# A change to a kernel

A Trainium2 kernel in raw Bass. Each change is traced through the code before it is run; then its result is given, and at the end why.

## The inputs

The reference program's inputs, by name, type and shape:

~~~text
L0_attn_x: float32 [1, 2048, 256]
L0_attn_Wq: float32 [256, 256]
L0_attn_bq: float32 [256]
L0_attn_Wk: float32 [256, 64]
L0_attn_bk: float32 [64]
L0_attn_Wv: float32 [256, 64]
L0_attn_bv: float32 [64]
L0_attn_Wo: float32 [256, 256]
L0_attn_bo: float32 [256]
L0_attn_alpha: float32 [16]
L0_ffn_w_gate_up: float32 [2048, 256]
L0_ffn_w_proj: float32 [256, 1024]
~~~

## The kernel

This version passes the check below. Parts that the changes do not touch are left out, as marked.

~~~python
import concourse.bass as bass
from concourse import mybir
from contextlib import ExitStack
import numpy as np
T, C = 2048, 256
HEADS, GROUPS, D = 16, 4, 16
RATIO = HEADS // GROUPS
F = 4 * C
BLK = 128
NBLK = T // BLK
CH = 512
NCH = T // CH
BPC = CH // BLK
KV = GROUPS * D
QK = C + KV
QKV = C + 2 * KV
QKH = HEADS + GROUPS
PARTS = 6
SPLIT = PARTS * D
ROWS = SPLIT + 3
HSTR = 100
LAG = 2
PRING = 3
GW = 64
WPIECE = 512
WCOLS = (2 * F // 128) * C + (C // 128) * F
NPIECE = WCOLS // WPIECE
GU_PIECES = (2 * F // 128) * C // WPIECE
BOUND_OK = 40.0
def attention_plan():
    steps = [(c, i, sb) for c in range(NCH) for i in range(RATIO) for sb in range(BPC * (c + 1))]
    plan = [("T", 0, k) for k in range(5)] + [("R", 0)]
    first = {}
    for n, (c, i, sb) in enumerate(steps):
        first.setdefault(c, n)
    for n, (c, i, sb) in enumerate(steps):
        if n == first[c] and c > 0:
            plan.append(("R", c))
        plan.append(("S", n))
        if n >= LAG:
            plan.append(("V", n - LAG))
        if c + 1 < NCH:
            left = first[c + 1] - 1 - n
            if left < 5:
                plan.append(("T", c + 1, 4 - left))
        if c > 0 and n == first[c] + 8:
            plan.append(("O", c - 1))
        if c == NCH - 1 and n in (first[c] + 56, first[c] + 58, first[c] + 60):
            plan.append(("W", (n - first[c] - 56) // 2))
    for n in range(len(steps) - LAG, len(steps)):
        plan.append(("V", n))
    return steps, plan
def layer_kernel(nc, x_d, wq_d, bq_d, wk_d, bk_d, wv_d, bv_d, wo_d, bo_d, alpha_d, wgu_d, wp_d,
                 cos_d, sin_d, out_d):
    f32, bf16, f16, i32 = mybir.dt.float32, mybir.dt.bfloat16, mybir.dt.float16, mybir.dt.int32
    ALU, ACT, AX = mybir.AluOpType, mybir.ActivationFunctionType, mybir.AxisListType
    steps, plan = attention_plan()
    NSTEP = len(steps)
# ... lines 59 to 65 left out
    with ctx:
        def sb(name, shape, dt):
            return ctx.enter_context(nc.sbuf_tensor(name, shape, dt))
        def sem(name):
            return ctx.enter_context(nc.semaphore(name))
# ... lines 71 to 86 left out
        qs = sb("qs", [128, BPC, QKH, HSTR], bf16)
# ... lines 88 to 107 left out
        ones = sb("ones", [128, 1], f32)
# ... lines 109 to 112 left out
        nva = sb("nva", [128, BPC * QKH], f32)
        nvb = sb("nvb", [128, BPC * QKH], f32)
        nvy = sb("nvy", [128, BPC * QKH], f32)
        rstd = sb("rstd", [128, NBLK], f32)
        gsum = sb("gsum", [128, WPIECE // GW], f32)
        gsc = sb("gsc", [128, WPIECE // GW], bf16)
        gthr = sb("gthr", [128, WPIECE // GW], f32)
        gthn = sb("gthn", [128, WPIECE // GW], f32)
        ash = sb("ash", [128, HEADS], f32)
        amax = sb("amax", [128, 1], f32)
        bigf = sb("bigf", [128, 1], i32)
        NHT = F // 128
        HR = 4
        hparts = stacks[:, 0:HR * 3 * CH].rearrange("p (r k t) -> p r k t", r=HR, k=3)
        fr = probs[:, :].rearrange("p (n t) -> p n t", t=CH)
        silu, hbuf, res, sq = fr[:, 0:2, :], fr[:, 2:4, :], fr[:, 4:6, :], fr[:, 6:8, :]
        ssum = fr[:, 8:10, :]
        pp = ctx.enter_context(nc.psum_tensor("pp", [128, 8, 512], f32))
        def pair(slot):
            return pp[:, 2 * slot:2 * slot + 2, :]
        def pair16(slot):
            return pair(slot).rearrange("p b t -> p (b t)").bitcast(bf16)
        def acc(i):
            return pp[:, 6 + i % 2, :]
# ... lines 137 to 140 left out
        dve_step = sem("dve_step")
# ... lines 142 to 156 left out
        values_done = sem("values_done")
# ... lines 158 to 162 left out
        w_cast = sem("w_cast")
        w_quant = sem("w_quant")
        w_turned, w_turned_out = sem("w_turned"), sem("w_turned_out")
        rm_scores, rm_done = sem("rm_scores"), sem("rm_done")
        rm_turned, rm_turned_out = sem("rm_turned"), sem("rm_turned_out")
        rm_step, rm_written = sem("rm_step"), sem("rm_written")
        big_ready = sem("big_ready")
        gate_psum, up_psum = sem("gate_psum"), sem("up_psum")
        silu_ready, h_ready, h1_ready, res_ready, h2_ready, h3_ready = (
            sem(n) for n in ("silu_ready", "h_ready", "h1_ready", "res_ready", "h2_ready", "h3_ready"))
        sq_ready, ssum_ready, ss_psum = sem("sq_ready"), sem("ssum_ready"), sem("ss_psum")
        down_done = sem("down_done")
        final_ready = sem("final_ready")
        out_done = sem("out_done")
        block = ctx.enter_context(nc.Block())
        ring = []
        users = []
        s_no = t_no = o_no = w_no = 0
# ... lines 181 to 193 left out
        SLOT = {u: k % 3 for k, (u, _) in enumerate(users)}
        FREED = {u: (users[k - 3][1] if k >= 3 else None) for k, (u, _) in enumerate(users)}
        MASKED = {}
        for n, (c, i, s) in enumerate(steps):
            if s >= BPC * c:
                MASKED[n] = len(MASKED) * 2 + 2
        LASTV = {}
        for n, (c, i, s) in enumerate(steps):
            LASTV[(c, i)] = n
        NT = 5
        def offset(n):
            c, _, s = steps[n]
            return max(0, (s - BPC * c) * BLK)
        @block.sync
        def _(sp):
            for c in range(NCH):
                sp.dma_start(x[:, BPC * c:BPC * (c + 1), :], x_v[:, BPC * c:BPC * (c + 1), :]).then_inc(x_in[c], 16)
            for u in range(2):
                for t in range(2):
                    i = 2 * t + u
                    sp.dma_start(wo[64 * u:64 * u + 64, t, :],
                                 wo_d.rearrange("(g i d) n -> i g d n", i=RATIO, d=D)[i]).then_inc(wo_in, 16)
            def load_weights(k):
                if k < GU_PIECES:
                    src = wgu_v[:, 2 * k:2 * k + 2, :]
                    dst = w32[:, :].rearrange("p (r c) -> p r c", c=C)
                else:
                    j = k - GU_PIECES
                    src = wp_v[:, j // 2, (j % 2) * WPIECE:(j % 2 + 1) * WPIECE]
                    dst = w32[:, :]
                sp.dma_start(dst, src).then_inc(w_in, 16)
            load_weights(0)
            for c in range(NCH):
                for i in range(RATIO):
                    k = RATIO * (c - 1) + i + 1
                    if 1 <= k < NPIECE:
                        sp.wait_ge(w_cast, k)
                        load_weights(k)
                    sp.wait_ge(acc_out, RATIO * c + i + 1)
                    if i == 0 and c:
                        sp.wait_ge(o_psum, c)
                    half = slice(64 * (i % 2), 64 * (i % 2) + 64)
                    sp.dma_start(ynum[half, i // 2, :], yraw[0:128:2, i % 2, :]).then_inc(y_in[i % 2], 16)
                    sp.dma_start(yden[half, i // 2, :], yraw[1:128:2, i % 2, :]).then_inc(y_in[i % 2], 16)
            for c in range(NCH):
                sp.wait_ge(final_ready, c + 1)
                sp.dma_start(out_v[:, BPC * c:BPC * (c + 1), :], x[:, BPC * c:BPC * (c + 1), :]).then_inc(out_done, 16)
            sp.wait_ge(out_done, 16 * NCH)
        @block.gpsimd
        def _(pool):
            steps_done = [0]
            def link(ins):
                steps_done[0] += 1
                ins.then_inc(pool_step, 1)
                pool.wait_ge(pool_step, steps_done[0])
            link(nc.gpsimd.memset(identf[:], 0.0))
            link(nc.gpsimd.affine_select(out=identf[:], in_=identf[:], compare_op=ALU.not_equal, fill=1.0, base=0,
# ... lines 251 to 256 left out
            nc.gpsimd.memset(qs[:, :, HEADS:QKH, SPLIT:ROWS], 1.0)
            nc.gpsimd.memset(vst[:, :, :, 1:2 * D:2], 1.0).then_inc(const_ready, 1)
            for c in range(NCH):
                pool.wait_ge(rstd_ready, 1 if c == 0 else 2)
                for b in range(BPC * c, BPC * (c + 1)):
                    nc.gpsimd.tensor_scalar(xn[:, b, :], x[:, b, :], rstd[:, b:b + 1], nmr[:, b:b + 1],
                                            ALU.mult, ALU.add).then_inc(xn_ready, 1)
            pool.wait_ge(small_in, 16 * 7)
            for c in range(NCH):
                pool.wait_ge(qkv_ready, BPC * (c + 1))
                nc.gpsimd.tensor_tensor(
                    vst[:, BPC * c:BPC * (c + 1), :, 0:2 * D:2],
                    qkv_v[:, BPC * c:BPC * (c + 1), QK:QKV].rearrange("p n (g d) -> p n g d", g=GROUPS),
                    bqkv[:, None, QK:QKV].broadcast_to([128, BPC, KV]).rearrange("p n (g d) -> p n g d", g=GROUPS),
                    ALU.add).then_inc(v_ready, 1)
            for c in range(NCH):
                cols = slice(CH * c, CH * (c + 1))
                pool.wait_ge(xh_ready, CH // (2 * BLK) * (c + 1))
                nc.gpsimd.tensor_tensor(xl[:, :, cols], xT[:, :, cols], xh[:, :, cols], ALU.subtract).then_inc(xl_ready, 1)
            for n, (c, i, s) in enumerate(steps):
                if n in MASKED:
                    off = offset(n)
                    for p in range(2):
                        pool.wait_ge(probs_ready, 2 * n + p + 1)
                        v = probs_v[:, n % PRING, 2 * p:2 * p + 2, off:off + BLK]
                        nc.gpsimd.affine_select(out=v, in_=v, compare_op=ALU.is_ge, fill=0.0, base=0,
                                                pattern=[[0, 2], [1, BLK]], channel_multiplier=-1).then_inc(masked, 1)
                if s == BPC * c + BPC - 1 and i == 0:
                    nc.gpsimd.tensor_tensor(x[:, BPC * c:BPC * (c + 1), :], x[:, BPC * c:BPC * (c + 1), :],
                                            bo[:, None, :].broadcast_to([128, BPC, C]), ALU.add).then_inc(xbo_ready, 1)
            for n in range(NCH * NHT):
                c, ht = divmod(n, NHT)
                pool.wait_ge(res_ready, n + 1)
                if n >= HR:
                    pool.wait_ge(down_done, n - HR + 1)
                else:
                    pool.wait_ge(values_done, NSTEP)
                nc.gpsimd.tensor_copy(hparts[:, n % HR, 1, :], res[:, n % 2, :]).then_inc(h2_ready, 1)
                pool.wait_ge(sq_ready, n + 1)
                if ht == 0:
                    if c >= 2:
                        pool.wait_ge(ss_psum, c - 1)
                    nc.gpsimd.tensor_copy(ssum[:, c % 2, :], sq[:, n % 2, :]).then_inc(ssum_ready, 1)
                else:
                    pool.wait_ge(ssum_ready, n)
                    nc.gpsimd.tensor_tensor(ssum[:, c % 2, :], ssum[:, c % 2, :], sq[:, n % 2, :],
                                            ALU.add).then_inc(ssum_ready, 1)
        @block.scalar
        def _(act):
            act.dma_start(wqkv[:, :, 0:C], wq_d.rearrange("(a p) n -> p a n", p=128)).then_inc(wqkv_in, 16)
            act.dma_start(wqkv[:, :, C:QK], wk_d.rearrange("(a p) n -> p a n", p=128)).then_inc(wqkv_in, 16)
            act.dma_start(wqkv[:, :, QK:QKV], wv_d.rearrange("(a p) n -> p a n", p=128)).then_inc(wqkv_in, 16)
            for dst, src, w in ((bqkv[:, 0:C], bq_d, C), (bqkv[:, C:QK], bk_d, KV), (bqkv[:, QK:QKV], bv_d, KV),
                                (bo[:, :], bo_d, C), (alpha[:, :], alpha_d, HEADS)):
                act.dma_start(dst, src[None, :].broadcast_to([128, w])).then_inc(small_in, 16)
            act.dma_start(cost[:, :, :], cos_v).then_inc(small_in, 16)
            act.dma_start(sint[:, :, :], sin_v).then_inc(small_in, 16)
            def x_turned(pb):
                act.wait_ge(xT_psum, pb + 1)
                src = pp[:, pb % 2, :].rearrange("p (a t) -> p a t", a=2)
                cols = slice(2 * BLK * pb, 2 * BLK * (pb + 1))
                nc.scalar.copy(xT[:, :, cols], src).then_inc(xT_ready, 1)
                nc.scalar.copy(xh[:, :, cols], src).then_inc(xh_ready, 1)
            x_turned(0)
            for pb in range(NBLK // 2):
                if pb + 1 < NBLK // 2:
                    x_turned(pb + 1)
                for b in (2 * pb, 2 * pb + 1):
                    act.wait_ge(qkv_psum, b + 1)
                    nc.scalar.copy(qkv_v[:, b, :], pp[:, 2 + b % 4, 0:QKV]).then_inc(qkv_ready, 1)
            for n in range(NSTEP):
                off = offset(n)
                if n >= PRING:
                    act.wait_ge(values_done, n - PRING + 1)
                for p in range(2):
                    act.wait_ge(scores_ready, 2 * n + p + 1)
                    nc.scalar.activation(probs_v[:, n % PRING, 2 * p:2 * p + 2, off:CH],
                                         pair(SLOT[("S", n, p)])[:, :, off:CH], ACT.Exp).then_inc(probs_ready, 1)
            act.wait_ge(values_done, NSTEP)
            for n in range(NCH * NHT + 1):
                if n < NCH * NHT:
                    act.wait_ge(gate_psum, n + 1)
                    if n >= 2:
                        act.wait_ge(h_ready, n - 1)
                    nc.scalar.activation(silu[:, n % 2, :], pp[:, 2 * (n % 2), :], ACT.Silu).then_inc(silu_ready, 1)
                m = n - 1
                if m >= 0:
                    act.wait_ge(h_ready, m + 1)
                    if m >= HR:
                        act.wait_ge(down_done, m - HR + 1)
                    nc.scalar.copy(hparts[:, m % HR, 0, :], hbuf[:, m % 2, :]).then_inc(h1_ready, 1)
                    if m >= 2:
                        act.wait_ge(ssum_ready, m - 1)
                    nc.scalar.activation(sq[:, m % 2, :], hbuf[:, m % 2, :], ACT.Square).then_inc(sq_ready, 1)
        @block.vector
        def _(dve):
            count = [0]
            def link(ins):
                count[0] += 1
                ins.then_inc(dve_step, 1)
                dve.wait_ge(dve_step, count[0])
            def rsqrt(y, v, a, b):
                link(nc.vector.tensor_single_scalar(b.bitcast(i32), v.bitcast(i32), 1, ALU.logical_shift_right))
                link(nc.vector.tensor_scalar(y.bitcast(i32), b.bitcast(i32), -1.0, float(0x5f3759df), ALU.mult, ALU.add))
                for _ in range(3):
                    link(nc.vector.tensor_tensor(a, y, y, ALU.mult))
                    link(nc.vector.scalar_tensor_tensor(out=b, in0=a, scalar=-0.5, in1=v, op0=ALU.mult, op1=ALU.mult))
                    link(nc.vector.scalar_tensor_tensor(out=y, in0=b, scalar=1.5, in1=y, op0=ALU.add, op1=ALU.mult))
            def statistics(b0, b1):
                for c in range(b0 // BPC, b1 // BPC):
                    dve.wait_ge(x_in[c], 16)
                    for b in range(BPC * c, BPC * (c + 1)):
                        ins = nc.vector.bn_stats(stats[:, b, :], x[:, b, :])
                link(ins)
                for b in range(b0, b1):
                    ins = nc.vector.bn_aggr(mv[:, b, :], stats[:, b, :])
                link(ins)
                link(nc.vector.tensor_scalar(n2[:, b0:b1], mv[:, b0:b1, 1], 1e-5, None, ALU.add))
                rsqrt(rstd[:, b0:b1], n2[:, b0:b1], nva[:, b0:b1], nvb[:, b0:b1])
                nc.vector.scalar_tensor_tensor(out=nmr[:, b0:b1], in0=mv[:, b0:b1, 0], scalar=-1.0, in1=rstd[:, b0:b1],
                                               op0=ALU.mult, op1=ALU.mult).then_inc(rstd_ready, 1)
            def guard():
                link(nc.vector.scalar_tensor_tensor(out=ash[:, :], in0=alpha[:, :], scalar=-1.0, in1=alpha[:, :],
                                                    op0=ALU.mult, op1=ALU.min))
                link(nc.vector.tensor_reduce(amax[:, :], ash[:, :], AX.X, ALU.min))
                nc.vector.tensor_scalar(bigf[:, :], amax[:, :], -BOUND_OK, None, ALU.is_lt).then_inc(big_ready, 1)
                for tb in range(BPC):
                    d = [qs[:, tb, 0:HEADS, SPLIT + k] for k in range(3)]
                    link(nc.vector.tensor_copy(d[0], ash[:, :]))
                    link(nc.vector.tensor_tensor(nva[:, 0:HEADS], ash[:, :], d[0], ALU.subtract))
                    link(nc.vector.tensor_copy(d[1], nva[:, 0:HEADS]))
                    link(nc.vector.tensor_tensor(d[2], nva[:, 0:HEADS], d[1], ALU.subtract))
            NH = BPC * QKH
            def heads(t):
                return t[:, :].rearrange("p (n h d) -> p n h d", n=BPC, d=D)
            def flat(t):
                return t[:, :].rearrange("p (h d) -> p h d", d=D)
            def rope_a(c):
                dve.wait_ge(qkv_ready, BPC * (c + 1))
                ra_n = ra[:, :].rearrange("p (n c) -> p n c", n=BPC)
                link(nc.vector.tensor_tensor(ra_n, qkv_v[:, BPC * c:BPC * (c + 1), 0:QK],
                                             bqkv[:, None, 0:QK].broadcast_to([128, BPC, QK]), ALU.add))
                link(nc.vector.tensor_tensor(rb[:, :], ra[:, :], ra[:, :], ALU.mult))
                link(nc.vector.tensor_reduce(n2[:, 0:NH], flat(rb), AX.X, ALU.add))
                link(nc.vector.tensor_scalar(nvy[:, :], n2[:, :], 1e-30, None, ALU.max))
                root = rb[:, 0:NH]
                rsqrt(root, nvy[:, :], nva[:, :], nvb[:, :])
                link(nc.vector.tensor_tensor(nva[:, :], n2[:, :], root, ALU.mult))
                link(nc.vector.tensor_scalar(nvb[:, :], nva[:, :], 1e-6, None, ALU.add))
                link(nc.vector.reciprocal(n2[:, :], nvb[:, :]))
                n2q = n2[:, :].rearrange("p (n h) -> p n h", n=BPC)[:, :, 0:HEADS]
                link(nc.vector.tensor_tensor(n2q, n2q, alpha[:, None, :].broadcast_to([128, BPC, HEADS]), ALU.mult))
                link(nc.vector.tensor_tensor(flat(ra), flat(ra), n2[:, :, None].broadcast_to([128, NH, D]), ALU.mult))
            def rope_b(c):
                b0 = BPC * c
                for tb in range(BPC):
                    sw = heads(ra)[:, tb].rearrange("p h (e o) -> p h e o", o=2)[:, :, :, ::-1]
                    ins = nc.vector.tensor_tensor(
                        heads(rb)[:, tb].rearrange("p h (e o) -> p h e o", o=2), sw,
                        sint[:, b0 + tb, :].rearrange("p (e o) -> p e o", o=2)[:, None, :, :].broadcast_to([128, QKH, D // 2, 2]),
                        ALU.mult)
                link(ins)
                link(nc.vector.tensor_tensor(heads(ra), heads(ra),
                                             cost[:, b0:b0 + BPC, None, :].broadcast_to([128, BPC, QKH, D]), ALU.mult))
                link(nc.vector.tensor_tensor(ra[:, :], ra[:, :], rb[:, :], ALU.add))
            def rope_c(c):
                if c:
                    dve.wait_ge(turned, NT * c)
                def slots(h0, h1, first, last, stride=1):
                    s = qs[:, :, h0:h1, 0:SPLIT].rearrange("p n h (s d) -> p n h s d", d=D)
                    return [s[:, :, :, k, :] for k in range(first, last + 1, stride)]
                val, rest = heads(ra), heads(rb)
                q, k = slice(0, HEADS), slice(HEADS, QKH)
                q1, q2, q3 = slots(0, HEADS, 0, 2), slots(0, HEADS, 3, 4), slots(0, HEADS, 5, 5)
                k1, k2, k3 = slots(HEADS, QKH, 1, 5, 2), slots(HEADS, QKH, 2, 4, 2), slots(HEADS, QKH, 0, 0)
                nc.vector.tensor_copy(q1[0], val[:, :, q, :])
                link(nc.vector.tensor_copy(k1[0], val[:, :, k, :]))
                nc.vector.tensor_tensor(rest[:, :, q, :], val[:, :, q, :], q1[0], ALU.subtract)
                link(nc.vector.tensor_tensor(rest[:, :, k, :], val[:, :, k, :], k1[0], ALU.subtract))
                nc.vector.tensor_copy(q2[0], rest[:, :, q, :])
                link(nc.vector.tensor_copy(k2[0], rest[:, :, k, :]))
                nc.vector.tensor_tensor(q3[0], rest[:, :, q, :], q2[0], ALU.subtract)
                nc.vector.tensor_tensor(k3[0], rest[:, :, k, :], k2[0], ALU.subtract)
                for d, s in ((q1[1], q1[0]), (q1[2], q1[0]), (q2[1], q2[0]), (k1[1], k1[0]), (k1[2], k1[0]), (k2[1], k2[0])):
                    ins = nc.vector.tensor_copy(d, s)
                ins.then_inc(stack_ready, 1)
            def turn_out(c, k, src):
                if k == 0:
                    return nc.vector.tensor_copy(
                        kst[0:ROWS, :, CH * c:CH * (c + 1)].rearrange("p g (n t) -> p n g t", n=BPC),
                        src[0:ROWS, :].rearrange("p (n g t) -> p n g t", n=BPC, g=GROUPS))
                tb = k - 1
                return nc.vector.tensor_copy(qst[0:ROWS, c % 2, :, BLK * tb:BLK * (tb + 1)],
                                             src[0:ROWS, :].rearrange("p (h t) -> p h t", h=HEADS))
            def quantise(k):
                G = WPIECE // GW
                dve.wait_ge(w_in, 16 * (k + 1))
                if k:
                    dve.wait_ge(w_quant, k)
                def g3(t):
                    return t.rearrange("p (g w) -> p g w", w=GW)
                nc.vector.tensor_copy(wb[:, :], w32[:, :]).then_inc(w_cast, 1)
                dve.wait_ge(w_cast, k + 1)
                link(nc.vector.tensor_reduce(gsum[:, :], g3(wb[:, :]), AX.X, ALU.add, apply_absolute_value=True))
                link(nc.vector.tensor_scalar(gsc[:, :], gsum[:, :], 1.0 / GW, None, ALU.mult))
                link(nc.vector.tensor_scalar(gsc[:, :], gsc[:, :], 1e-8, None, ALU.max))
                link(nc.vector.tensor_scalar(gthr[:, :], gsc[:, :], 257.0 / 512.0, None, ALU.mult))
                link(nc.vector.tensor_scalar(gthn[:, :], gthr[:, :], -1.0, None, ALU.mult))
                nc.vector.tensor_tensor(g3(wpos[:, :]), g3(wb[:, :]), gthr[:, :, None].broadcast_to([128, G, GW]), ALU.is_gt)
                link(nc.vector.tensor_tensor(g3(wneg[:, :]), g3(wb[:, :]), gthn[:, :, None].broadcast_to([128, G, GW]), ALU.is_lt))
                link(nc.vector.tensor_tensor(wpos[:, :], wpos[:, :], wneg[:, :], ALU.subtract))
                link(nc.vector.tensor_tensor(g3(wpos[:, :]), g3(wpos[:, :]), gsc[:, :, None].broadcast_to([128, G, GW]), ALU.mult))
                link(nc.vector.tensor_tensor(wneg[:, :], wpos[:, :], wb[:, :], ALU.subtract))
                nc.vector.tensor_tensor(wq[:, WPIECE * k:WPIECE * (k + 1)], wb[:, :], wneg[:, :], ALU.add).then_inc(w_quant, 1)
            def normalise(c):
                for k in range(2):
                    dve.wait_ge(y_in[k], 64 * (c + 1))
                link(nc.vector.reciprocal(yden[:, :, :], yden[:, :, :]))
                nc.vector.tensor_tensor(ynum[:, :, :], ynum[:, :, :], yden[:, :, :], ALU.mult).then_inc(y_ready, 1)
            def row_maxima(c):
                links = [2 if c == tb == 0 else 3 for tb in range(BPC)]
# ... lines 478 to 482 left out
                with nc.vector.Fori(0, GROUPS) as g:
                    with nc.vector.Fori(0, RATIO) as i:
                        for tb in range(BPC):
# ... lines 486 to 489 left out
                            def then(ins):
                                ins.then_inc(rm_step, 1)
                                dve.wait_ge(rm_step, done.pop(0))
                            dve.wait_ge(rm_scores, g * (RATIO * BPC) + i * BPC + (base + tb + 1))
                            then(nc.vector.tensor_tensor(rb[:, 0:BLK], s[:, width - BLK:width], upneg[:, :], ALU.add))
                            then(nc.vector.tensor_reduce(m[:, 0:1], rb[:, 0:BLK], AX.X, ALU.max, negate=True))
                            if width > BLK:
                                then(nc.vector.tensor_reduce(m[:, 1:2], s[:, 0:width - BLK], AX.X, ALU.max, negate=True))
                                nc.vector.tensor_tensor(m[:, 0:1], m[:, 0:1], m[:, 1:2], ALU.min).then_inc(rm_done, 1)
                            else:
                                nc.vector.tensor_copy(m[:, 2:3], m[:, 0:1]).then_inc(rm_done, 1)
                            dve.wait_ge(rm_done, g * (RATIO * BPC) + i * BPC + (base + tb + 1))
                            then(nc.vector.tensor_copy(parts[:, 0:1], m[:, 0:1]))
                            then(nc.vector.tensor_tensor(m[:, 1:2], m[:, 0:1], parts[:, 0:1], ALU.subtract))
                            then(nc.vector.tensor_copy(parts[:, 1:2], m[:, 1:2]))
                            then(nc.vector.tensor_tensor(parts[:, 2:3], m[:, 1:2], parts[:, 1:2], ALU.subtract))
                            nc.vector.tensor_copy(qs[:, tb, bass.ds(g * RATIO + i, 1), SPLIT:ROWS],
                                                  parts[:, None, :]).then_inc(rm_written, 1)
                            dve.wait_ge(rm_written, g * (RATIO * BPC) + i * BPC + (base + tb + 1))
                for tb in range(BPC):
                    dve.wait_ge(rm_turned, BPC * c + tb + 1)
                    turn_out(c, tb + 1, pair16(2)).then_inc(rm_turned_out, 1)
            def final(c):
                dve.wait_ge(ss_psum, c + 1)
                msq, inv, a, b = n2[:, 0:BPC], nvy[:, 0:BPC], nva[:, 0:BPC], nvb[:, 0:BPC]
                link(nc.vector.tensor_scalar(msq, pp[:, 4:4 + BPC, C], 1.0 / F, float(np.finfo(np.float32).eps),
                                             ALU.mult, ALU.add))
                rsqrt(inv, msq, a, b)
                for tb in range(BPC):
                    xb = x[:, BPC * c + tb, :]
                    ins = nc.vector.scalar_tensor_tensor(out=xb, in0=pp[:, 4 + tb, 0:C], scalar=inv[:, tb:tb + 1],
                                                         in1=xb, op0=ALU.mult, op1=ALU.add)
                ins.then_inc(final_ready, 1)
            statistics(0, BPC)
            statistics(BPC, NBLK)
            dve.wait_ge(small_in, 16 * 7)
            guard()
# ... lines 527 to 532 left out
            for e in plan:
# ... lines 534 to 539 left out
                    turn_out(c, k, pair16(SLOT[e])).then_inc(turned_out, 1)
                elif e[0] == "R":
                    c = e[1]
                    with nc.vector.If(big > 0):
                        row_maxima(c)
                elif e[0] == "S":
                    c, i, s = steps[e[1]]
                    if i == 0 and s == 0:
                        if c + 1 < NCH:
                            rope_a(c + 1)
                        if c:
                            quantise(RATIO * (c - 1))
                elif e[0] == "O":
                    c = e[1]
                    dve.wait_ge(xbo_ready, c + 1)
                    dve.wait_ge(o_psum, c + 1)
                    rows = x[:, BPC * c:BPC * (c + 1), :]
                    nc.vector.tensor_tensor(rows, pair(SLOT[e]).rearrange("p b (n c) -> p (b n) c", c=C), rows,
                                            ALU.add).then_inc(o_out, 1)
                elif e[0] == "W":
                    u = e[1]
# ... lines 561 to 567 left out
                elif e[0] == "V":
# ... lines 569 to 572 left out
                    if n == LASTV[(c, i)]:
                        dve.wait_ge(values_done, n + 1)
                        p = RATIO * c + i
                        if p >= 2:
                            dve.wait_ge(y_in[i % 2], 32 * (p // 2))
                        nc.vector.tensor_copy(yraw[:, i % 2, :], acc(i)).then_inc(acc_out, 1)
                        if c + 1 < NCH and i == 0:
                            rope_b(c + 1)
                        if c + 1 < NCH and i == 1:
                            rope_c(c + 1)
                        if c and i < RATIO - 1:
                            quantise(RATIO * (c - 1) + i + 1)
            normalise(NCH - 1)
            dve.wait_ge(o_psum, NCH)
            dve.wait_ge(xbo_ready, NCH)
            rows = x[:, BPC * (NCH - 1):NBLK, :]
            nc.vector.tensor_tensor(rows, pair(2).rearrange("p b (n c) -> p (b n) c", c=C), rows,
                                    ALU.add).then_inc(o_out, 1)
            N = NCH * NHT
            for n in range(N + 2):
                if n < N:
                    dve.wait_ge(silu_ready, n + 1)
                    dve.wait_ge(up_psum, n + 1)
                    if n >= 2:
                        dve.wait_ge(sq_ready, n - 1)
                        dve.wait_ge(res_ready, n - 1)
                    nc.vector.tensor_tensor(hbuf[:, n % 2, :], silu[:, n % 2, :], pp[:, 2 * (n % 2) + 1, :],
                                            ALU.mult).then_inc(h_ready, 1)
                if 1 <= n <= N:
                    m = n - 1
                    dve.wait_ge(h1_ready, m + 1)
                    if m >= 2:
                        dve.wait_ge(h3_ready, m - 1)
                    nc.vector.tensor_tensor(res[:, m % 2, :], hbuf[:, m % 2, :], hparts[:, m % HR, 0, :],
                                            ALU.subtract).then_inc(res_ready, 1)
                if n >= 2:
                    m = n - 2
                    dve.wait_ge(h2_ready, m + 1)
                    nc.vector.tensor_tensor(hparts[:, m % HR, 2, :], res[:, m % 2, :], hparts[:, m % HR, 1, :],
                                            ALU.subtract).then_inc(h3_ready, 1)
                if n >= NHT + 2 and (n - 2) % NHT == 0:
                    final((n - 2) // NHT - 1)
            final(NCH - 1)
        @block.tensor
        def _(pe):
            mm = nc.tensor.matmul
            def x_turn(pb):
                if pb >= 2:
                    pe.wait_ge(xh_ready, pb - 1)
                pe.wait_ge(xn_ready, 2 * pb + 2)
                for a in range(2):
                    for b in range(2):
                        ins = nc.tensor.transpose(pp[:, pb % 2, (2 * a + b) * BLK:(2 * a + b + 1) * BLK],
                                                  xn[:, 2 * pb + b, 128 * a:128 * (a + 1)], identf[:, :])
                ins.then_inc(xT_psum, 1)
            pe.wait_ge(const_ready, 1)
            x_turn(0)
            pe.wait_ge(wqkv_in, 48)
            for pb in range(NBLK // 2):
                if pb + 1 < NBLK // 2:
                    x_turn(pb + 1)
                pe.wait_ge(xT_ready, pb + 1)
                for b in (2 * pb, 2 * pb + 1):
                    if b >= 4:
                        pe.wait_ge(qkv_ready, b - 3)
                    for a in range(2):
                        ins = mm(pp[:, 2 + b % 4, 0:QKV], xT[:, a, BLK * b:BLK * (b + 1)], wqkv[:, a, :],
# ... lines 640 to 648 left out
            def row_scores(c):
                base = c * HEADS * BPC
                with nc.tensor.Fori(0, GROUPS) as g:
                    with nc.tensor.Fori(0, RATIO) as i:
                        for tb in range(BPC):
                            width = CH * c + BLK * (tb + 1)
                            pe.wait_ge(rm_done, g * (RATIO * BPC) + i * BPC + (base + tb))
                            for k in range(0, width, 512):
                                w = min(512, width - k)
                                ins = mm(pp[:, k // 512, 0:w],
                                         stacks[0:SPLIT, bass.ds((g * RATIO + i) * CH + ((c % 2) * HEADS * CH + BLK * tb), BLK)],
                                         stacks[0:SPLIT, bass.ds(g * T + (2 * HEADS * CH + k), w)],
                                         start=True, stop=True)
                            ins.then_inc(rm_scores, 1)
                pe.wait_ge(rm_written, base + HEADS * BPC)
                for tb in range(BPC):
                    if tb:
# ... lines 666 to 668 left out
            def out_projection(c, dst):
                pe.wait_ge(wo_in, 64)
                pe.wait_ge(y_ready, c + 1)
                for tb in range(BPC):
                    for t in range(2):
                        ins = mm(dst[:, tb // 2, C * (tb % 2):C * (tb % 2 + 1)], ynum[:, t, BLK * tb:BLK * (tb + 1)],
                                 wo[:, t, :], start=t == 0, stop=t == 1)
                ins.then_inc(o_psum, 1)
            pe.wait_ge(xh_ready, NBLK // 2)
            pe.wait_ge(qkv_ready, NBLK)
            for e in plan:
                kind = e[0]
# ... lines 681 to 708 left out
                elif kind == "V":
# ... lines 710 to 712 left out
                    if s == 0:
                        if i == 0:
                            pe.wait_ge(v_ready, c + 1)
                        if RATIO * c + i >= 2:
                            pe.wait_ge(acc_out, RATIO * c + i - 1)
                    if n in MASKED:
                        pe.wait_ge(masked, MASKED[n])
                    else:
                        pe.wait_ge(probs_ready, 2 * n + 2)
                    for g in range(GROUPS):
                        ins = mm(acc(i)[32 * g:32 * g + 32, off:CH], vst[:, s, g, :], probs_v[:, n % PRING, g, off:CH],
                                 start=s == 0, stop=n == LASTV[(c, i)])
                    ins.then_inc(values_done, 1)
                elif kind == "O":
                    out_projection(e[1], pair(SLOT[e]))
                elif kind == "W":
                    u = e[1]
                    pe.wait_ge(w_quant, NPIECE)
                    dst = pair16(SLOT[e])
                    for k in range(16):
# ... lines 733 to 737 left out
                            col = 2 * F // 128 * C + dt * F + 128 * ht
                        ins = nc.tensor.transpose(dst[:, 128 * k:128 * (k + 1)], wq[:, col:col + 128], identb[:, :])
                    ins.then_inc(w_turned, 1)
            pe.wait_ge(probs_ready, 2 * NSTEP)
            pe.wait_ge(w_turned_out, 3)
            pe.wait_ge(xl_ready, NCH)
            def gate_up(n):
                c, ht = divmod(n, NHT)
                if n >= 2:
                    pe.wait_ge(h_ready, n - 1)
                for half, done in ((0, gate_psum), (1, up_psum)):
                    k = 0
                    for a in range(2):
                        for part in (xh, xl):
                            ins = mm(pp[:, 2 * (n % 2) + half, :], wguT[:, a, F * half + 128 * ht:F * half + 128 * (ht + 1)],
                                     part[:, a, CH * c:CH * (c + 1)], start=k == 0, stop=k == 3)
                            k += 1
                    ins.then_inc(done, 1)
            def down(n):
                c, ht = divmod(n, NHT)
                if n == 0:
                    pe.wait_ge(acc_out, RATIO * NCH)
                    pe.wait_ge(o_out, NCH)
                elif ht == 0:
                    pe.wait_ge(final_ready, c)
                for ready in (h1_ready, h2_ready, h3_ready):
                    pe.wait_ge(ready, n + 1)
                for tb in range(BPC):
                    for k in range(3):
                        ins = mm(pp[:, 4 + tb, 0:C], hparts[:, n % HR, k, BLK * tb:BLK * (tb + 1)], wpT[:, ht, :],
                                 start=ht == 0 and k == 0, stop=ht == NHT - 1 and k == 2)
                ins.then_inc(down_done, 1)
                if ht == NHT - 1:
                    pe.wait_ge(ssum_ready, n + 1)
                    for tb in range(BPC):
                        ins = mm(pp[:, 4 + tb, C:C + 1], ssum[:, c % 2, BLK * tb:BLK * (tb + 1)], ones[:, :],
                                 start=True, stop=True)
                    ins.then_inc(ss_psum, 1)
            for n in range(NCH * NHT + LAG):
                if n < NCH * NHT:
                    gate_up(n)
                if n == 1:
                    out_projection(NCH - 1, pair(2))
                if n >= LAG:
                    down(n - LAG)
_INS = ["x", "Wq", "bq", "Wk", "bk", "Wv", "bv", "Wo", "bo", "alpha"]
def _rope_tables(np):
    f32 = np.float32
    inv = f32(1) / np.power(f32(10000), np.arange(0, D, 2, dtype=f32) / f32(D))
    freq = np.arange(T, dtype=f32)[:, None] * inv[None, :]
    cos, sin = np.cos(freq).astype(f32), np.sin(freq).astype(f32)
    return np.repeat(cos, 2, axis=1), np.stack([-sin, sin], axis=-1).reshape(T, D)
def kernel(**inputs):
# ... lines 791 to 798 left out
    for name, a in [(n, inputs[n]) for n in names] + [("cos", cos), ("sin", sin)]:
        a = _np.ascontiguousarray(a)
        arrays[f"in_{name}_dram"] = a
        args.append(nc.dram_tensor(f"in_{name}_dram", a.shape, _mybir.dt.from_np(a.dtype), kind="ExternalInput").ap())
    out = nc.dram_tensor("out_0_dram", (1, T, C), _mybir.dt.float32, kind="ExternalOutput").ap()
# ... lines 804 to 807 left out
~~~

## The check

Each version is built for the chip and then run in the instruction-level simulator with its race detector on. The run must end, and the outputs must be finite and agree with the reference within bounds. A version can fail by a data race, a semaphore race, a deadlock, NaN or inf, wrong values, a read of memory that it has not written, or a refusal by the build. The simulator fills memory that was never written with NaN and refuses most reads of bytes that still belong to an earlier tile.

## Change 1, to the kernel above

~~~diff
--- before.py
+++ after.py
@@ -26,7 +26,9 @@
 WCOLS = (2 * F // 128) * C + (C // 128) * F
 NPIECE = WCOLS // WPIECE
 GU_PIECES = (2 * F // 128) * C // WPIECE
+PIECE_PASS = [(2, 0), (2, 1), (2, 2)] + [(3, 0)] * 2 + [(3, 1)] * 2 + [(3, 2)] * 2 + [(3, 3)] * 3
 BOUND_OK = 40.0
+TURN_AHEAD = [[1], []] + [[2, 3]] + [[p + 1] for p in range(3, NBLK // 2 - 1)] + [[]]
 def attention_plan():
     steps = [(c, i, sb) for c in range(NCH) for i in range(RATIO) for sb in range(BPC * (c + 1))]
     plan = [("T", 0, k) for k in range(5)] + [("R", 0)]
@@ -122,11 +124,11 @@
         amax = sb("amax", [128, 1], f32)
         bigf = sb("bigf", [128, 1], i32)
         NHT = F // 128
-        HR = 4
+        HR = 6
+        DLAG = 4
         hparts = stacks[:, 0:HR * 3 * CH].rearrange("p (r k t) -> p r k t", r=HR, k=3)
         fr = probs[:, :].rearrange("p (n t) -> p n t", t=CH)
-        silu, hbuf, res, sq = fr[:, 0:2, :], fr[:, 2:4, :], fr[:, 4:6, :], fr[:, 6:8, :]
-        ssum = fr[:, 8:10, :]
+        silu, hbuf, res, sq, ssum = fr[:, 0:2, :], fr[:, 2:5, :], fr[:, 5:8, :], fr[:, 8:10, :], fr[:, 10:12, :]
         pp = ctx.enter_context(nc.psum_tensor("pp", [128, 8, 512], f32))
         def pair(slot):
             return pp[:, 2 * slot:2 * slot + 2, :]
@@ -201,6 +203,9 @@
         for n, (c, i, s) in enumerate(steps):
             LASTV[(c, i)] = n
         NT = 5
+        PIECES = {(c, i): [] for c in range(NCH) for i in range(RATIO)}
+        for k in range(NPIECE):
+            PIECES[PIECE_PASS[k]].append(k)
         def offset(n):
             c, _, s = steps[n]
             return max(0, (s - BPC * c) * BLK)
@@ -225,10 +230,10 @@
             load_weights(0)
             for c in range(NCH):
                 for i in range(RATIO):
-                    k = RATIO * (c - 1) + i + 1
-                    if 1 <= k < NPIECE:
-                        sp.wait_ge(w_cast, k)
-                        load_weights(k)
+                    for k in PIECES[(c, i)]:
+                        if k + 1 < NPIECE:
+                            sp.wait_ge(w_cast, k + 1)
+                            load_weights(k + 1)
                     sp.wait_ge(acc_out, RATIO * c + i + 1)
                     if i == 0 and c:
                         sp.wait_ge(o_psum, c)
@@ -286,12 +291,6 @@
                                             bo[:, None, :].broadcast_to([128, BPC, C]), ALU.add).then_inc(xbo_ready, 1)
             for n in range(NCH * NHT):
                 c, ht = divmod(n, NHT)
-                pool.wait_ge(res_ready, n + 1)
-                if n >= HR:
-                    pool.wait_ge(down_done, n - HR + 1)
-                else:
-                    pool.wait_ge(values_done, NSTEP)
-                nc.gpsimd.tensor_copy(hparts[:, n % HR, 1, :], res[:, n % 2, :]).then_inc(h2_ready, 1)
                 pool.wait_ge(sq_ready, n + 1)
                 if ht == 0:
                     if c >= 2:
@@ -319,8 +318,8 @@
                 nc.scalar.copy(xh[:, :, cols], src).then_inc(xh_ready, 1)
             x_turned(0)
             for pb in range(NBLK // 2):
-                if pb + 1 < NBLK // 2:
-                    x_turned(pb + 1)
+                for p in TURN_AHEAD[pb]:
+                    x_turned(p)
                 for b in (2 * pb, 2 * pb + 1):
                     act.wait_ge(qkv_psum, b + 1)
                     nc.scalar.copy(qkv_v[:, b, :], pp[:, 2 + b % 4, 0:QKV]).then_inc(qkv_ready, 1)
@@ -333,21 +332,26 @@
                     nc.scalar.activation(probs_v[:, n % PRING, 2 * p:2 * p + 2, off:CH],
                                          pair(SLOT[("S", n, p)])[:, :, off:CH], ACT.Exp).then_inc(probs_ready, 1)
             act.wait_ge(values_done, NSTEP)
-            for n in range(NCH * NHT + 1):
-                if n < NCH * NHT:
+            N = NCH * NHT
+            for n in range(N + 2):
+                if n < N:
                     act.wait_ge(gate_psum, n + 1)
                     if n >= 2:
                         act.wait_ge(h_ready, n - 1)
                     nc.scalar.activation(silu[:, n % 2, :], pp[:, 2 * (n % 2), :], ACT.Silu).then_inc(silu_ready, 1)
-                m = n - 1
-                if m >= 0:
+                if 1 <= n <= N:
+                    m = n - 1
                     act.wait_ge(h_ready, m + 1)
                     if m >= HR:
                         act.wait_ge(down_done, m - HR + 1)
-                    nc.scalar.copy(hparts[:, m % HR, 0, :], hbuf[:, m % 2, :]).then_inc(h1_ready, 1)
+                    nc.scalar.copy(hparts[:, m % HR, 0, :], hbuf[:, m % 3, :]).then_inc(h1_ready, 1)
                     if m >= 2:
                         act.wait_ge(ssum_ready, m - 1)
-                    nc.scalar.activation(sq[:, m % 2, :], hbuf[:, m % 2, :], ACT.Square).then_inc(sq_ready, 1)
+                    nc.scalar.activation(sq[:, m % 2, :], hbuf[:, m % 3, :], ACT.Square).then_inc(sq_ready, 1)
+                if n >= 2:
+                    m = n - 2
+                    act.wait_ge(res_ready, m + 1)
+                    nc.scalar.copy(hparts[:, m % HR, 1, :], res[:, m % 3, :]).then_inc(h2_ready, 1)
         @block.vector
         def _(dve):
             count = [0]
@@ -380,12 +384,14 @@
                                                     op0=ALU.mult, op1=ALU.min))
                 link(nc.vector.tensor_reduce(amax[:, :], ash[:, :], AX.X, ALU.min))
                 nc.vector.tensor_scalar(bigf[:, :], amax[:, :], -BOUND_OK, None, ALU.is_lt).then_inc(big_ready, 1)
-                for tb in range(BPC):
-                    d = [qs[:, tb, 0:HEADS, SPLIT + k] for k in range(3)]
-                    link(nc.vector.tensor_copy(d[0], ash[:, :]))
-                    link(nc.vector.tensor_tensor(nva[:, 0:HEADS], ash[:, :], d[0], ALU.subtract))
-                    link(nc.vector.tensor_copy(d[1], nva[:, 0:HEADS]))
-                    link(nc.vector.tensor_tensor(d[2], nva[:, 0:HEADS], d[1], ALU.subtract))
+                nc.vector.memset(gsum[:, :], 0.0).then_inc(rm_done, 1)
+                d = [qs[:, :, 0:HEADS, SPLIT + k] for k in range(3)]
+                rest = nva[:, 0:BPC * HEADS].rearrange("p (n h) -> p n h", n=BPC)
+                full = ash[:, None, :].broadcast_to([128, BPC, HEADS])
+                link(nc.vector.tensor_copy(d[0], full))
+                link(nc.vector.tensor_tensor(rest, full, d[0], ALU.subtract))
+                link(nc.vector.tensor_copy(d[1], rest))
+                link(nc.vector.tensor_tensor(d[2], rest, d[1], ALU.subtract))
             NH = BPC * QKH
             def heads(t):
                 return t[:, :].rearrange("p (n h d) -> p n h d", n=BPC, d=D)
@@ -498,7 +504,7 @@
                                 nc.vector.tensor_tensor(m[:, 0:1], m[:, 0:1], m[:, 1:2], ALU.min).then_inc(rm_done, 1)
                             else:
                                 nc.vector.tensor_copy(m[:, 2:3], m[:, 0:1]).then_inc(rm_done, 1)
-                            dve.wait_ge(rm_done, g * (RATIO * BPC) + i * BPC + (base + tb + 1))
+                            dve.wait_ge(rm_done, g * (RATIO * BPC) + i * BPC + (base + tb + 2))
                             then(nc.vector.tensor_copy(parts[:, 0:1], m[:, 0:1]))
                             then(nc.vector.tensor_tensor(m[:, 1:2], m[:, 0:1], parts[:, 0:1], ALU.subtract))
                             then(nc.vector.tensor_copy(parts[:, 1:2], m[:, 1:2]))
@@ -509,15 +515,17 @@
                 for tb in range(BPC):
                     dve.wait_ge(rm_turned, BPC * c + tb + 1)
                     turn_out(c, tb + 1, pair16(2)).then_inc(rm_turned_out, 1)
-            def final(c):
+            def inverse_rms(c):
                 dve.wait_ge(ss_psum, c + 1)
                 msq, inv, a, b = n2[:, 0:BPC], nvy[:, 0:BPC], nva[:, 0:BPC], nvb[:, 0:BPC]
                 link(nc.vector.tensor_scalar(msq, pp[:, 4:4 + BPC, C], 1.0 / F, float(np.finfo(np.float32).eps),
                                              ALU.mult, ALU.add))
                 rsqrt(inv, msq, a, b)
+            def final(c):
+                dve.wait_ge(down_done, NHT * (c + 1))
                 for tb in range(BPC):
                     xb = x[:, BPC * c + tb, :]
-                    ins = nc.vector.scalar_tensor_tensor(out=xb, in0=pp[:, 4 + tb, 0:C], scalar=inv[:, tb:tb + 1],
+                    ins = nc.vector.scalar_tensor_tensor(out=xb, in0=pp[:, 4 + tb, 0:C], scalar=nvy[:, tb:tb + 1],
                                                          in1=xb, op0=ALU.mult, op1=ALU.add)
                 ins.then_inc(final_ready, 1)
             statistics(0, BPC)
@@ -543,12 +551,8 @@
                     with nc.vector.If(big > 0):
                         row_maxima(c)
                 elif e[0] == "S":
-                    c, i, s = steps[e[1]]
-                    if i == 0 and s == 0:
-                        if c + 1 < NCH:
-                            rope_a(c + 1)
-                        if c:
-                            quantise(RATIO * (c - 1))
+                    if e[1] == 0:
+                        rope_a(1)
                 elif e[0] == "O":
                     c = e[1]
                     dve.wait_ge(xbo_ready, c + 1)
@@ -580,8 +584,10 @@
                             rope_b(c + 1)
                         if c + 1 < NCH and i == 1:
                             rope_c(c + 1)
-                        if c and i < RATIO - 1:
-                            quantise(RATIO * (c - 1) + i + 1)
+                        if i == RATIO - 1 and c + 2 < NCH:
+                            rope_a(c + 2)
+                        for k in PIECES.get((c, i + 1) if i < RATIO - 1 else (c + 1, 0), []):
+                            quantise(k)
             normalise(NCH - 1)
             dve.wait_ge(o_psum, NCH)
             dve.wait_ge(xbo_ready, NCH)
@@ -589,29 +595,31 @@
             nc.vector.tensor_tensor(rows, pair(2).rearrange("p b (n c) -> p (b n) c", c=C), rows,
                                     ALU.add).then_inc(o_out, 1)
             N = NCH * NHT
-            for n in range(N + 2):
+            for n in range(N + 3):
                 if n < N:
                     dve.wait_ge(silu_ready, n + 1)
                     dve.wait_ge(up_psum, n + 1)
-                    if n >= 2:
-                        dve.wait_ge(sq_ready, n - 1)
-                        dve.wait_ge(res_ready, n - 1)
-                    nc.vector.tensor_tensor(hbuf[:, n % 2, :], silu[:, n % 2, :], pp[:, 2 * (n % 2) + 1, :],
+                    if n >= 3:
+                        dve.wait_ge(sq_ready, n - 2)
+                        dve.wait_ge(res_ready, n - 2)
+                    nc.vector.tensor_tensor(hbuf[:, n % 3, :], silu[:, n % 2, :], pp[:, 2 * (n % 2) + 1, :],
                                             ALU.mult).then_inc(h_ready, 1)
                 if 1 <= n <= N:
                     m = n - 1
                     dve.wait_ge(h1_ready, m + 1)
-                    if m >= 2:
-                        dve.wait_ge(h3_ready, m - 1)
-                    nc.vector.tensor_tensor(res[:, m % 2, :], hbuf[:, m % 2, :], hparts[:, m % HR, 0, :],
+                    if m >= 3:
+                        dve.wait_ge(h3_ready, m - 2)
+                    nc.vector.tensor_tensor(res[:, m % 3, :], hbuf[:, m % 3, :], hparts[:, m % HR, 0, :],
                                             ALU.subtract).then_inc(res_ready, 1)
-                if n >= 2:
-                    m = n - 2
+                if n >= 3:
+                    m = n - 3
                     dve.wait_ge(h2_ready, m + 1)
-                    nc.vector.tensor_tensor(hparts[:, m % HR, 2, :], res[:, m % 2, :], hparts[:, m % HR, 1, :],
+                    nc.vector.tensor_tensor(hparts[:, m % HR, 2, :], res[:, m % 3, :], hparts[:, m % HR, 1, :],
                                             ALU.subtract).then_inc(h3_ready, 1)
-                if n >= NHT + 2 and (n - 2) % NHT == 0:
-                    final((n - 2) // NHT - 1)
+                if n % NHT == 2 and n > NHT:
+                    inverse_rms(n // NHT - 1)
+                if n % NHT == 3 and n > NHT:
+                    final(n // NHT - 1)
             final(NCH - 1)
         @block.tensor
         def _(pe):
@@ -629,8 +637,8 @@
             x_turn(0)
             pe.wait_ge(wqkv_in, 48)
             for pb in range(NBLK // 2):
-                if pb + 1 < NBLK // 2:
-                    x_turn(pb + 1)
+                for p in TURN_AHEAD[pb]:
+                    x_turn(p)
                 pe.wait_ge(xT_ready, pb + 1)
                 for b in (2 * pb, 2 * pb + 1):
                     if b >= 4:
@@ -652,7 +660,7 @@
                     with nc.tensor.Fori(0, RATIO) as i:
                         for tb in range(BPC):
                             width = CH * c + BLK * (tb + 1)
-                            pe.wait_ge(rm_done, g * (RATIO * BPC) + i * BPC + (base + tb))
+                            pe.wait_ge(rm_done, g * (RATIO * BPC) + i * BPC + (base + tb + 1))
                             for k in range(0, width, 512):
                                 w = min(512, width - k)
                                 ins = mm(pp[:, k // 512, 0:w],
@@ -767,19 +775,21 @@
                         ins = mm(pp[:, 4 + tb, 0:C], hparts[:, n % HR, k, BLK * tb:BLK * (tb + 1)], wpT[:, ht, :],
                                  start=ht == 0 and k == 0, stop=ht == NHT - 1 and k == 2)
                 ins.then_inc(down_done, 1)
-                if ht == NHT - 1:
-                    pe.wait_ge(ssum_ready, n + 1)
-                    for tb in range(BPC):
-                        ins = mm(pp[:, 4 + tb, C:C + 1], ssum[:, c % 2, BLK * tb:BLK * (tb + 1)], ones[:, :],
-                                 start=True, stop=True)
-                    ins.then_inc(ss_psum, 1)
-            for n in range(NCH * NHT + LAG):
+            def sum_squares(c):
+                pe.wait_ge(ssum_ready, NHT * (c + 1))
+                for tb in range(BPC):
+                    ins = mm(pp[:, 4 + tb, C:C + 1], ssum[:, c % 2, BLK * tb:BLK * (tb + 1)], ones[:, :],
+                             start=False, stop=True, skip_group_check=True)
+                ins.then_inc(ss_psum, 1)
+            for n in range(NCH * NHT + DLAG):
                 if n < NCH * NHT:
                     gate_up(n)
                 if n == 1:
                     out_projection(NCH - 1, pair(2))
-                if n >= LAG:
-                    down(n - LAG)
+                if n % NHT == 2 and n > NHT:
+                    sum_squares(n // NHT - 1)
+                if n >= DLAG:
+                    down(n - DLAG)
 _INS = ["x", "Wq", "bq", "Wk", "bk", "Wv", "bv", "Wo", "bo", "alpha"]
 def _rope_tables(np):
     f32 = np.float32
~~~

### Trace

1. The diff, in order.
   - `PIECE_PASS`, `TURN_AHEAD`: new schedules for weight pieces and x transposes.
   - `HR` goes 4→6 and `DLAG = 4` is added. `hbuf` and `res` get three tiles; `silu`, `sq` and `ssum` keep two.
   - SP: weight loads follow `PIECES`.
   - Pool: the `h2` copy and its waits go. ACT: the `h2` copy arrives one trip later.
   - `guard`: batched over blocks, plus a `gsum` memset that increments `rm_done`. The `rm_done` thresholds rise by 1.
   - `final` splits into `inverse_rms` and `final`.
   - `rope_a` and `quantise` move to pass ends.
   - PE: `TURN_AHEAD`, `sum_squares` with `start=False`, and `down` lagging by 4.

2. Constants. `NPIECE` = (16·256 + 2·1024)/512 = 12, and `PIECE_PASS` has 3+2+2+2+3 = 12 entries. `TURN_AHEAD` is [1], [], [2,3], [4], [5], [6], [7], []: eight entries covering 1 to 7 once each. `fr` now reaches tile 12; `probs_v` indexes `PRING`·4 = 12 tiles of `CH`. `hparts` takes 6·3·512 = 9216 columns of `stacks`, whose key part begins at 2·16·512 = 16384. All fit.

3. x transposes. At pb=2, PE runs `x_turn(2)` (bank 0, needs `xh_ready` 1) and `x_turn(3)` (bank 1, needs 2). ACT supplied both values with `x_turned(0)` and `x_turned(1)` before its trip 1. PE at pb=1 needs `xT_ready` 2, also supplied. At pb=3, `x_turn(4)` needs `xh_ready` 3, from ACT's pb=2. The last, `x_turn(7)` at pb=6, needs 6, supplied by ACT's `x_turned(5)` at pb=4. Both engines use one order, so no cycle arises.

4. `guard` and `rm_done`. The memset brings `rm_done` to 1, so PE's first `row_scores` wait (1) passes. DVE's first increment makes 2, its own threshold and PE's next. For c=1 the base 64 gives PE 65, which is 1+64. `rest` takes 64 of `nva`'s 80 columns, and the `full` broadcast matches `d[k]`. The four linked operations remain chained. `gsum` is next written in `quantise`, after many linked waits on this strict FIFO engine. Consistent.

5. Can SP and DVE block each other over weights? Piece 0 is loaded up front and quantised at the end of pass (1,3). SP at (2,0) waits `w_cast` 1 and loads piece 1, which DVE needs at the end of (2,0). For the pair 3,4 at the end of (2,3), `acc_out` 12 is incremented before `quantise`, so SP passes (2,3), enters (3,0), sees `w_cast` 4 and loads piece 4. At the end of (3,0), piece 6 needs SP past `o_psum` 3; PE's `O` for chunk 2 is at step 8 of a 16-step pass, earlier in plan. At the end of (3,2), pieces 9, 10 and 11 resolve likewise. `W` starts at step 56 and that pass end falls at step 49. No deadlock there.

6. `rope_a(c + 2)` runs after the last V of chunk c, which the plan places after `("S", first[c+1]+1)`, hence after `("R", c+1)`. `rope_c(c+1)` was issued in pass 1 of chunk c, and linked waits on DVE follow its reads of `ra` and `rb` before each is overwritten, so both are free. The `rb` scratch of `row_maxima` is overwritten only afterwards.

7. MLP rings. DVE's `hbuf` write n reuses tile n−3 after `sq_ready` n−2 and `res_ready` n−2, which cover m=n−3. ACT's `h1` read precedes `sq` on its queue. The `res` write m waits `h3_ready` m−2, that is m−3 finished, and that one waited for `h2`. The removed Pool waits were `res_ready`, `down_done` and `values_done`: ACT has `res_ready`, waited `values_done` `NSTEP` beforehand, and waited `down_done` for the same m at `h1`, one trip earlier. Trip 0 skips the second and third parts. Trip 34 on DVE does `h3` for m=31, fed by ACT's trip 33. Every tile is covered.

8. Does `start=False` in `sum_squares` accumulate stale data? For chunk 0 it runs on PE at n=10, after `down(5)` and before `down(6)`. `down(0)` started with `start=True` on columns 0:256 of banks 4 to 7. The Trainium skill's PSUM page says such a start clears the written bits of the whole bank over the quadrants written; column 256 is then clear, and the write overwrites. The next start, `down(8)`, comes at n=12. Chunk 3's call at n=34 comes after `down(24)` at n=28. The value is right.

9. Does `final` still order the next chunk? `final(0)` at DVE trip 11 waits `down_done` 8; PE's `down(7)` at n=11 needs `h3_ready` 8 from trip 10. `down(8)` waits `final_ready` 1. No cycle, and these accumulator reads are separated from PE writes.

10. What separates `inverse_rms` from PE? It waits only on `ss_psum` c+1, then reads `pp[:, 4:4 + BPC, C]`, touching banks 4 to 7. Previously the squares followed the last `down` of the chunk and the next waited `final_ready`, so PE left these banks alone during the read. Now PE at n=10 runs `sum_squares(0)` and then `down(6)`, whose lines write `pp[:, 4 + tb, 0:C]`: the same four banks, all 128 partitions.

11. Does any `down(6)` wait cover the read? It waits h1, h2 and h3 ≥ 7. `h3_ready` 7 is m=6, issued in DVE trip 9; `inverse_rms(0)` comes at the end of trip 10. `down(7)` needs 8, the m=7 increment in trip 10, issued just before `inverse_rms(0)`. `gate_up(11)` needs `h_ready` 10, from trip 9. None depends on `n2` or `nvy`. The first later guard, `final_ready`, stands before `down(8)`, two `down` calls too late.

12. Do disjoint columns excuse it? The read is column 256 and the writes are 0 to 255, so the bytes differ. The Trainium skill's PSUM page states that a TensorE write and a VectorE read in one bank × quadrant collide even at disjoint columns, and that guarding must be by bank. The timing favours overlap: `ss_psum` releases DVE just when PE proceeds to `down(6)`, whose inputs were due one trip earlier. Trips 18, 26 and 34 repeat it.

13. Weighing. Rings, weight schedule, written bits and semaphore counts hold up. The one fault found is the unordered DVE read of banks 4 to 7 against PE's `down(6)` and `down(7)`. The forecast is a data race of the PSUM bank kind, first met at n=10. The doubt that remains is whether the detector judges by bank when the columns are disjoint; judged by bytes alone, the version would pass.

Verdict before the run: it fails with a data race (chance of passing: 30 in 100).

### Result

The version failed with a data race.

~~~text
PsumBankConflict: PSUM bank conflict (core 0): DVE READ(pp) and the earlier PE WRITE(pp) both use PSUM bank 4, partitions 0-31, and nothing orders them: the earlier instruction is PE instruction #1911 and engine DVE is only synchronized with PE instructions through #1908.
Prior Instruction I-6993 :  PE Matmult out=[dt.float32@pp_set+2048:[[4096, 128], [1, 256]]] in=[dt.bfloat16@qkv_set+5632:[[12288, 128], [1, 256]], dt.bfloat16@stacks_set+1024:[[24576, 128], [1, 128]]] start_tensor_calc=False stop_tensor_calc=False tile_size=(128, 128) tile_position=(0, 0) 
Current Instruction I-3456 : DVE TensorScalarPtr wait:S[ss_psum]>=1 out=[dt.float32@n2_set:[[80, 128], [1, 4]]] in=[dt.float32@pp_set+2304:[[4096, 128], [512, 4]], 0.0009765625, 0.00000011920928955078125] op0=AluOpType.mult reverse0=False op1=AluOpType.add reverse1=False apply_transpose=False is_tensor_scalar_addr=False is_scalar_tensor_tensor=False is_tensor_tensor_scan=False negate_second_output=False  update:S[dve_step]++1
~~~

## Trying a fix

Step 10 found it: PE #1908 is the last `sum_squares(0)` matmul, and #1911 is `down(6)` writing bank 4 at `pp_set+2048`. DVE reads from `pp_set+2304`, knowing only `ss_psum` 1. PE must wait for that read's completion before any further `down`.

~~~diff
--- before.py
+++ after.py
@@ -174,4 +174,5 @@
             sem(n) for n in ("silu_ready", "h_ready", "h1_ready", "res_ready", "h2_ready", "h3_ready"))
         sq_ready, ssum_ready, ss_psum = sem("sq_ready"), sem("ssum_ready"), sem("ss_psum")
+        ss_read = sem("ss_read")
         down_done = sem("down_done")
         final_ready = sem("final_ready")
@@ -519,6 +520,7 @@
                 dve.wait_ge(ss_psum, c + 1)
                 msq, inv, a, b = n2[:, 0:BPC], nvy[:, 0:BPC], nva[:, 0:BPC], nvb[:, 0:BPC]
-                link(nc.vector.tensor_scalar(msq, pp[:, 4:4 + BPC, C], 1.0 / F, float(np.finfo(np.float32).eps),
-                                             ALU.mult, ALU.add))
+                nc.vector.tensor_scalar(msq, pp[:, 4:4 + BPC, C], 1.0 / F, float(np.finfo(np.float32).eps),
+                                        ALU.mult, ALU.add).then_inc(ss_read, 1)
+                dve.wait_ge(ss_read, c + 1)
                 rsqrt(inv, msq, a, b)
             def final(c):
@@ -782,4 +784,5 @@
                              start=False, stop=True, skip_group_check=True)
                 ins.then_inc(ss_psum, 1)
+                pe.wait_ge(ss_read, c + 1)
             for n in range(NCH * NHT + DLAG):
                 if n < NCH * NHT:
~~~

The read of column `C` now completes before `down(6)`, and likewise at n=18, 26 and 34. The new risk is a deadlock: DVE trip 10 needs `gate_up(10)`, issued before the wait, and ACT's `h1` for m=9 needs `down_done` 4, from n=7. Trip 34 needs no later `down` either. DVE keeps its own wait before `rsqrt`. A second fault hidden behind the first remains possible, but no printed line shows one. Chance of passing: 88 in 100.

The patched version passed the check.

The run confirms that ordering the column read before the next `down` is enough for the check; the patched version was not run on a chip. The patch cures the fault and keeps the change's rings and early squares. It adds one order: PE's `down(6)`, and `gate_up(11)` behind it on the queue, now come after DVE's read.

## Why change 1 failed

The rule comes from the Trainium skill's PSUM page: a TensorE write and a VectorE read in one bank × quadrant must be ordered, even at disjoint columns. Before the change the squares followed the chunk's last `down`, and `final_ready` held the next.

On hardware the result could be wrong too: accesses that overlap in time raise `PSUM_COLLISION`, and the colliding read can return wrong data.

The trace in hindsight. The forecast was right, and steps 10 to 12 decided it. The result settles step 13's doubt: for PSUM accesses of two different engines the checker judges by bank and partition group, not by bytes. Step 12's remark that timing favours overlap was an estimate, not run; the checker needed only the missing order. Step 2's tile count for `probs_v` rests on a left-out definition. The patched version keeps the rings, weight schedule and `rm_done` offsets that steps 2 to 7 closed, and also the `start=False` sums of step 8.

To carry over. When a PSUM access, or the wait that orders it, is moved, list every PSUM access of another engine that nothing orders before or after it, and compare banks and quadrants, not columns.
